# A change to a kernel

A Trainium2 kernel in raw Bass. Each change is traced through the code before it is run; then its result is given, and at the end why.

## The inputs

From the reference program:

~~~python
kernel_name = 'mk_seq_postln_d1_jaxref_r8_7c0e26'
_drawn_inputs = setup_inputs
def setup_inputs(seed: int=0):
    np.random.seed(seed)
    _w = jnp.asarray
    def _L0_attn_setup():
        import jax, jax.numpy as jnp
        import numpy as np
        B, T, D = (1, 256, 512)
        H, G = (32, 8)
        HD = D // H
        REP = H // G
        KV_DIM = 2 * HD * G
        key = jax.random.key(seed)
        k0, k1, k2, k3 = jax.random.split(key, 4)
        x = jax.random.normal(k0, (B, T, D), dtype=jnp.float32)
        Wq = jax.random.normal(k1, (D, D), dtype=jnp.float32) * 0.02
        Wkv = jax.random.normal(k2, (D, KV_DIM), dtype=jnp.float32) * 0.02
        Wo = jax.random.normal(k3, (D, D), dtype=jnp.float32) * 0.02
        bo = jnp.zeros((D,), dtype=jnp.float32)
        return {'x': x, 'Wq': Wq, 'Wkv': Wkv, 'Wo': Wo, 'bo': bo}
    _L0_attn_in = _L0_attn_setup()
    def _L0_ffn_setup():
        import jax, jax.numpy as jnp
        import numpy as np
        B_, S, D_IN, D_OUT = (4, 256, 512, 512)
        N, RANK, ALPHA = (8, 16, 32)
        SCALE = ALPHA / RANK
        key = jax.random.key(seed)
        kx, ka, kb, kw, kbias = jax.random.split(key, 5)
        x = jax.random.normal(kx, (B_, S, D_IN), dtype=jnp.float32)
        lora_A = jax.random.normal(ka, (N, RANK, D_IN), dtype=jnp.float32) * (1.0 / np.sqrt(D_IN))
        lora_B = jax.random.normal(kb, (N, D_OUT, RANK), dtype=jnp.float32) * (1.0 / np.sqrt(RANK))
        W = jax.random.normal(kw, (D_OUT, D_IN), dtype=jnp.float32) * (1.0 / np.sqrt(D_IN))
        bias = jax.random.normal(kbias, (D_OUT,), dtype=jnp.float32) * 0.01
        lora_weights = jnp.full((N,), 1.0 / N, dtype=jnp.float32)
        return {'x': x, 'lora_A': lora_A, 'lora_B': lora_B, 'W': W, 'bias': bias, 'lora_weights': lora_weights}
    _L0_ffn_in = _L0_ffn_setup()
    _d = {'L0_attn_x': _L0_attn_in['x'], 'L0_attn_Wq': _L0_attn_in['Wq'], 'L0_attn_Wkv': _L0_attn_in['Wkv'], 'L0_attn_Wo': _L0_attn_in['Wo'], 'L0_attn_bo': _L0_attn_in['bo'], 'L0_ffn_lora_A': _L0_ffn_in['lora_A'], 'L0_ffn_lora_B': _L0_ffn_in['lora_B'], 'L0_ffn_W': _L0_ffn_in['W'], 'L0_ffn_bias': _L0_ffn_in['bias'], 'L0_ffn_lora_weights': _L0_ffn_in['lora_weights']}
    _x0 = _d['L0_attn_x']
    _d['L0_attn_x'] = jax.random.normal(jax.random.fold_in(jax.random.key(seed), 1), (1, 1024, 512), dtype=_x0.dtype)
    del _x0
    return _d
def setup_inputs(seed=0):
    import zlib
    import numpy as np
    out = dict(_drawn_inputs(seed))
    spreads = {'L0_attn_bo': (0.0, 0.1), 'L0_ffn_lora_weights': (0.125, 0.2)}
    factors = {'L0_attn_Wq': 8.0, 'L0_attn_Wkv': 3.362, 'L0_attn_Wo': 3.759, 'L0_ffn_bias': 8.0}
    for name, (base, spread) in spreads.items():
        noise = np.random.default_rng([zlib.crc32(name.encode()), seed]).standard_normal(out[name].shape)
        drawn = base * np.exp(spread * noise) if base else spread * noise
        out[name] = jnp.asarray(drawn.astype(out[name].dtype))
    for name, factor in factors.items():
        out[name] = (out[name] * factor).astype(out[name].dtype)
    return out
~~~

## The kernel

This version passes the check below. Parts that the changes do not touch are left out, as marked.

~~~python
import numpy as np
import concourse.bass as bass
from concourse import mybir
from contextlib import ExitStack
F32 = mybir.dt.float32
F32R = mybir.dt.float32r
BF16 = mybir.dt.bfloat16
ACT = mybir.ActivationFunctionType
ALU = mybir.AluOpType
AX = mybir.AxisListType.X
P = 128
LOWEST = -3.0e38
# ... lines 13 to 15 left out
def postln_kernel(nc, x, wq, wkv, wo, bo, lora_a, lora_b, w, bias, lora_w, out):
    _, T, D = x.shape
    N_LORA, RANK, _ = lora_a.shape
    HD = 16
    H = D // HD
    G = wkv.shape[1] // (2 * HD)
    REP = H // G
    NC = D // P
# ... lines 24 to 26 left out
    KD = G * HD
    HC = P // HD
    SCALE = 1.0 / HD ** 0.5
    LORA_SCALE = ALPHA / RANK
    assert KD == P and N_LORA * RANK == P and D == HT == 512 and REP == 4 and NC == TB == 4
# ... lines 32 to 34 left out
    NU = 2 * G
    CYCLES = [(u, s, p) for u in range(NU) for s in range(2) for p in range(2 * (u // G) + s + 1)]
    FIRST = [CYCLES.index((u, 0, 0)) for u in range(NU)]
    NCYC = len(CYCLES)
    LEAD = 3
    SLOTS = 5
    NP_BUF = 3
    def half_of(u):
        return u // G
# ... lines 44 to 50 left out
    def pieces(cyc):
        first = [(0, range(0, 2), 0), (0, range(2, 4), 0)]
        return first + ([(1, range(0, 4), P)] if on_diagonal(cyc) else [(1, heads, 0) for _, heads, _ in first])
    def last_of(u, s):
        return CYCLES.index((u, s, 2 * half_of(u) + s))
# ... lines 56 to 61 left out
    CHUNKS = []
# ... lines 63 to 66 left out
            CHUNKS += [(u, qb, 1, heads) for heads in heads_in_banks((qb + 1) * P)]
    UNIT_CHUNKS = [sum(1 for ch in CHUNKS if ch[0] < u) for u in range(NU + 1)]
    def chunk_cost(ch):
        _, qb, own, heads = ch
        if not own:
            return 65 + HT
        return len(heads) * (80 + (qb + 1) * P)
    COST = [0]
# ... lines 75 to 81 stand in the diff
        SCORE_BANKS.append(SCORE_BANKS[-1] + len(pieces(c)))
# ... lines 83 to 89 stand in the diff
    LATER = [("Q", 1, c) for c in range(NC)] + [("bT", 0, 0)] + [("WE", 0, c) for c in range(NC)]
    JOBS += LATER
    JOB = {job: n for n, job in enumerate(JOBS)}
    RING = 4
    BLOCK_CYCLES = 2 * (2 + 1 + 4)
    BY_ACT = ("V", "VT")
    PROJ = [j for j in JOBS if j[0] in ("K", "Q")]
    PROJ_A = sum(1 for j in JOBS[:NJOB_A] if j in PROJ)
    def chunks_of_job(n, part):
        before, due = PLAN_A[n - 1][1] if n else 0, PLAN_A[n][1]
        a, b = (before + (max(before, due) - before) * p // 3 for p in (part, part + 1))
        return range(a, b)
    def nth(job, kinds):
        return sum(1 for j in JOBS[:JOB[job] + 1] if j[0] in kinds)
    DVE_KINDS = ("xT", "K", "Q", "bT", "WE")
    HIGH_KINDS = ("xT", "K", "Q", "WE")
    STEPS = [(kind, b, 0) for b in range(TB) for kind in ("T1a", "T1b", "T2", "WO", "T3", "FF")]
    FILL = dict(zip((2, 5, 8, 11, 13, 14, 17, 20, 22), LATER))
    for n, job in enumerate(STEPS):
        b, k = divmod(n, 6)
        at = ((0, 2, 5, 7, 10, 13) if b < TB - 1 else (0, 1, 3, 6, 9, 11))[k]
        FILL[FIRST[G] + BLOCK_CYCLES * b + at] = job
    assert len(FILL) == len(LATER + STEPS) and max(FILL) < NCYC - 2 and not set(FILL) & set(ROWS_AT)
    assert list(FILL) == sorted(FILL)
    POOL_AT = {c + 1: [("low", PROJ.index(job))] for c, job in FILL.items() if job in PROJ}
    for b in range(TB):
        POOL_AT.setdefault(3 * b + 7, []).append(("x", b))
        POOL_AT.setdefault(3 * b + 14, []).append(("wo", b))
        POOL_AT.setdefault(FIRST[G] + b, []).append(("x", TB + b))
        c = [c for c, job in FILL.items() if job == ("WO", b, 0)][0] + 2
# ... lines 120 to 125 stand in the diff
    def pe_time(c):
        kind = FILL[c][0] if c in FILL else None
        return HT * len(pieces(c)) * (1 + 1.1) / 2.4 + (PE_FILL.get(kind, 2600) if kind else 0)
    def dve_time(c):
        return DVE_FILL[FILL[c - 1][0]] if c - 1 in FILL else 0
    def level(chunks, cycles):
        total = COST[chunks[-1] + 1] - COST[chunks[0]]
        low, high = 0.0, 9.0
        for _ in range(40):
            ratio = (low + high) / 2
            room = [max(0.0, 1000 * ratio - 0.5 * dve_time(c) + 0.2 * pe_time(c)) for c in cycles]
            low, high = (low, ratio) if sum(room) > total else (ratio, high)
        done, due = 0.0, []
        for r in room:
            done += r
# ... lines 141 to 155 stand in the diff
        return [lot[len(lot) * q // 4:len(lot) * (q + 1) // 4] for q in range(4)]
    MAX_BANKS, ST_BANKS = 3, 3
    PV_BANK, MISC = 6, 7
    def place_banks():
        chunk_bank, chunk_behind, misc_bank, misc_behind = [], [], {}, {}
        user = {bank: None for bank in (*range(MAX_BANKS), MISC)}
        oldest = list(user)
        held, until = None, -1
        def take(bank, who):
            behind, user[bank] = user[bank], who
            oldest.remove(bank)
            oldest.append(bank)
            return behind
        def take_misc(job, cyc):
            late = cyc < 0 or cyc >= FIRST[NU - 1] - 6
            assert not late or held in (None, MISC)
            misc_bank[job] = held if held is not None else MISC if late else oldest[0]
            misc_behind[job] = take(misc_bank[job], job)
            return misc_bank[job], cyc + 1
        def take_chunk(n, bank):
            chunk_bank.append(bank)
            chunk_behind.append(take(bank, n))
        for n in range(DUE[0]):
            take_chunk(n, n % MAX_BANKS)
        held, until = take_misc(("rows", 0, 0), -1)
        for cyc in range(NCYC):
# ... lines 182 to 191 left out
    LONG = ("Q", "WO", "FF")
# ... lines 193 to 199 left out
    TAIL_POOL = [("root", 0), ("bias", 0), ("root", 1), ("bias", 1), ("root", 2), ("root", 3), ("root", 0),
                 ("bias", 2), ("root", 1), ("bias", 3), ("root", 2), ("root", 3)]
# ... lines 202 to 204 left out
    with ctx:
        def sb(name, shape, dt=F32):
            return ctx.enter_context(nc.sbuf_tensor(name, shape, dt))
        def sem(name):
            return ctx.enter_context(nc.semaphore(name))
        WIDE = SCORE_BANKS[rows_cycle(NU - 1) + 1]
        X = sb("X", [P, NT, D])
        RAW = sb("RAW", [P, NU, HT])
        wq_raw = RAW[:, G:G + 4, :]
        w_raw = RAW[:, G:G + 4, :]
        wo_raw = RAW[:, G + 4:G + 8, :]
        XT = sb("XT", [P, 2, NC, T], F32R)
        WE = XT[:, 0, :, 0:D]
        WEL = XT[:, 1, :, 0:D]
        CT = XT[:, :, :, D:D + 2 * P].rearrange("p a c (b t) -> p b a c t", b=2)
        X1T = XT[:, :, :, D + 2 * P:D + 4 * P].rearrange("p a c (b t) -> p b a c t", b=2)
        WQ = sb("WQ", [P, 2, NC, D + 2 * KD], F32R)
        QS = sb("QS", [P, SLOTS, REP, HT], BF16)
        KS = sb("KS", [P, G, T], BF16)
        VX = sb("VX", [P, NT, G, 2 * HD])
        PB = sb("PB", [P, NP_BUF, REP, HT])
        parts = sb("parts", [P, 2, NPART, HT], BF16)
        bias_bc = sb("bias_bc", [P, D])
# ... lines 228 to 232 left out
        coef = sb("coef", [P, N_LORA])
# ... lines 234 to 244 left out
        TC = sb("TC", [P, 9, D])
# ... lines 246 to 249 left out
        a_raw, bT = TC[:, 0, :], TC[:, 8, :]
        b_raw = TC[:, 1, :].rearrange("p (c n r) -> p c n r", c=NC, n=N_LORA)
        wkv_raw = TC[:, 2:4, :].rearrange("p a n -> p (a n)").rearrange("p (c n) -> p c n", c=NC)
        wkv_v = wkv_raw.rearrange("p c (g two d) -> p c two g d", two=2, d=HD)
# ... lines 254 to 257 left out
            return TC[:, 8, :] if n < 2 * TB else RAW[:, n % 4, :]
        norm_order = [(kind, b) for c, (kind, b, _) in FILL.items() if kind in ("WO", "FF")]
        norm_order += [(kind, B0 + i) for kind, i in TAIL if kind in ("WO", "FF")]
        NORM = {job: n for n, job in enumerate(norm_order)}
        PS = ctx.enter_context(nc.psum_tensor("PS", [P, 8, 512], F32))
        scr_q = nc.dram_tensor("scr_q", (2, NC, NPART, P, HT), BF16).ap()
        scr_k = nc.dram_tensor("scr_k", (2, NPART, KD, HT), BF16).ap()
        zeros = sem("zeros")
# ... lines 266 to 277 stand in the diff
        wo_high, wo_split = sem("wo_high"), sem("wo_split")
        rest_split = sem("rest_split")
        parts_ready = sem("parts_ready")
        parts_out = [sem(f"parts_out{b}") for b in range(2)]
        ks_first = sem("ks_first")
        ks_in = [sem(f"ks_in{h}") for h in range(2)]
        qs_in = [sem(f"qs_in{s}") for s in range(SLOTS)]
        max_scores = sem("max_scores")
        max_read = sem("max_read")
        nm_parts = sem("nm_parts")
        nm_turned = sem("nm_turned")
        nm_rows = sem("nm_rows")
        nm_in = sem("nm_in")
        scores = sem("scores")
        probs = sem("probs")
        masked = sem("masked")
        pv_done = sem("pv_done")
        raw_out = sem("raw_out")
        xr_ready = sem("xr_ready")
        dve_step, pool_step = sem("dve_step"), sem("pool_step")
        t1_done, t2_done, wo_done, t3_done, ffn_done = (sem(n) for n in (
            "t1_done", "t2_done", "wo_done", "t3_done", "ffn_done"))
        ctx_ready, ct_hi, ct_ready = sem("ctx_ready"), sem("ct_hi"), sem("ct_ready")
        ln_var, ln_root = sem("ln_var"), sem("ln_root")
        y1_read, x1_ready, x1_hi, x1t_ready = (sem(n) for n in ("y1_read", "x1_ready", "x1_hi", "x1t_ready"))
        x1b_ready, y2_read, out_ready = sem("x1b_ready"), sem("y2_read"), sem("out_ready")
        out_done = [sem(f"out_done{b}") for b in range(2)]
        def score_bank(e):
            return MAX_BANKS + e % ST_BANKS if e < WIDE else (e - WIDE) % (MAX_BANKS + ST_BANKS)
        def job_bank(n):
            return PS[:, 3 + n % RING if n < NJOB_A else MISC_BANK[JOBS[n]], :]
        def freed(job):
            kind, b, _ = job
            if kind == "rows":
                return nm_rows, b + 1
            if kind in ("T1a", "T1b"):
                return ctx_ready, 2 * b + (2 if kind == "T1b" else 1)
            if kind in ("T2", "WO", "T3", "FF"):
                return {"T2": ct_ready, "WO": y1_read, "T3": x1t_ready, "FF": y2_read}[kind], b + 1
            if kind in BY_ACT:
                return v_read, nth(job, BY_ACT)
            return job_freed, nth(job, DVE_KINDS)
        MISC_ORDER = [("rows", 0, 0)] + [FILL[c] if c in FILL else ("rows", ROWS_AT[c], 0)
                                         for c in range(NCYC) if c in FILL or c in ROWS_AT]
        FREED_BY_JOB = set(MISC_ORDER)
        def blocks(bank):
            return bank.rearrange("p (c t) -> p c t", c=NC)
        def wq_part(half, k):
            return WQ[:, half, :, k * P:(k + 1) * P].rearrange("p c (d j) -> p c d j", d=HD)
        def wq_part_raw(k):
            return wq_raw[:, :, k * P:(k + 1) * P].rearrange("p c (j d) -> p c d j", d=HD)
        x_v = x.rearrange("a (h b p) d -> (a h) p b d", h=2, p=P)
        out_v = out.rearrange("a (b p) d -> (a b) p d", p=P)
        block = ctx.enter_context(nc.Block())
        @block.sync
        def _(sp):
# ... lines 334 to 340 stand in the diff
            sp.dma_start(bias_bc[:, :], bias.partition_broadcast(P)).then_inc(bo_in, 16)
            def parts_to_dram(n):
                kind, h, c = PROJ[n]
                sp.wait_ge(parts_ready, n + 1)
                dst = scr_k[h] if kind == "K" else scr_q[h, c]
                sp.dma_start(dst.rearrange("a p t -> p a t"), parts[:, n % 2, :, :])\
                    .then_inc(parts_out[n % 2], 16)
            def parts_landed(n):
                sp.wait_ge(parts_out[n % 2], 16 * (n // 2 + 1))
            def load_keys(h, groups, landed):
                parts_landed(PROJ.index(("K", h, 0)))
                src = scr_k[h].rearrange("a (d g) t -> a d g t", g=G)[:, :, groups, :]
                for k, a in enumerate((0, 0, 0, 1, 1, 2)):
                    sp.dma_start(KS[k * HD:(k + 1) * HD, groups, h * HT:(h + 1) * HT], src[a]).then_inc(landed, 16)
            def load_queries(u):
                h, g = divmod(u, G)
                slot = u % SLOTS
                c, j0 = divmod(g * REP, HC)
                if u >= SLOTS:
                    sp.wait_ge(scores, SCORE_BANKS[FIRST[u - SLOTS + 1]])
                parts_landed(PROJ.index(("Q", h, c)))
                row = 0
                for run in (3, 2, 1):
                    sp.dma_start(QS[row:row + run * HD, slot, :, :],
# ... lines 365 to 367 left out
            def move_maxima(u):
                sp.wait_ge(nm_rows, u + 1)
                for a in range(NPART):
                    sp.dma_start(QS[ROWS + a:ROWS + a + 1, u % SLOTS, :, :], NMR[a * REP:(a + 1) * REP, u % 2, :])\
                        .then_inc(nm_in, 16)
            def store(b):
                sp.wait_ge(out_ready, b + 1)
                sp.dma_start(out_v[b], OUT[b % 2]).then_inc(out_done[b % 2], 16)
            for n in range(PROJ_A):
                if JOB[PROJ[n]] == ROWS0_AFTER + 1:
                    move_maxima(0)
                parts_to_dram(n)
                if n == 1:
                    load_keys(0, slice(0, 2), ks_first)
                    load_queries(0)
                    load_queries(1)
# ... lines 384 to 396 stand in the diff
                if n == 4:
# ... lines 398 to 403 stand in the diff
                    parts_to_dram(PROJ.index(FILL[cyc]))
                if cyc in ROWS_AT:
                    move_maxima(ROWS_AT[cyc])
                if cyc - 1 in FILL and FILL[cyc - 1][0] == "FF":
                    store(FILL[cyc - 1][1])
            for b in range(TB, NT):
                store(b)
            for s in range(2):
                sp.wait_ge(out_done[s], 16 * (NT // 2))
        @block.gpsimd
        def _(pool):
            step = [0]
            def link(ins):
                step[0] += 1
                ins.then_inc(pool_step, 1)
                pool.wait_ge(pool_step, step[0])
# ... lines 420 to 422 left out
            def low_part(n):
# ... lines 424 to 427 left out
            link(nc.gpsimd.memset(ident[:, :], 0.0))
            constant(nc.gpsimd.affine_select(out=ident[:, :], in_=ident[:, :], compare_op=ALU.not_equal, fill=1.0,
                                             base=0, pattern=[[-1, P]], channel_multiplier=1), 1)
            link(nc.gpsimd.memset(mask[:, :], 0.0))
# ... lines 432 to 435 left out
            link(nc.gpsimd.memset(minus_half[:, :], -0.5))
            def wq_low(k):
                pool.wait_ge(wq_high, k + 1)
                nc.gpsimd.tensor_tensor(wq_part(1, k), wq_part_raw(k), wq_part(0, k).bitcast(F32),
                                        ALU.subtract).then_inc(wq_split, 1)
            wq_low(0)
            wq_low(1)
            wq_low(2)
            wq_low(3)
            constant(nc.gpsimd.memset(VX[:, :, :, HD:2 * HD], 1.0), 5)
# ... lines 446 to 457 stand in the diff
            def split_wo(c):
                pool.wait_ge(wo_high, c + 1)
                nc.gpsimd.tensor_tensor(WQ[:, 1, c, 0:D], wo_raw[:, c, :], WQ[:, 0, c, 0:D].bitcast(F32),
                                        ALU.subtract).then_inc(wo_split, 1)
            roots = [0]
            def root():
                n = roots[0]
                roots[0] += 1
                pool.wait_ge(ln_var, n + 1)
                s = slice(n % 4, n % 4 + 1)
                link(nc.gpsimd.tensor_scalar(mv[:, n % 4, 1:2], mv[:, n % 4, 1:2], EPS, None, ALU.add))
                link(nc.gpsimd.tensor_tensor(rstd[:, s], mv[:, n % 4, 1:2], minus_half[:, 0:1], ALU.pow))
                nc.gpsimd.tensor_scalar(shift[:, s], mv[:, n % 4, 0:1], rstd[:, s], -1.0, ALU.mult, ALU.mult)                    .then_inc(ln_root, 1)
            def add_bias(b):
# ... lines 472 to 475 left out
            for cyc in range(NCYC):
                if on_diagonal(cyc):
                    for k, (_, heads, _) in enumerate(pieces(cyc)):
                        pool.wait_ge(probs, SCORE_BANKS[cyc] + k + 1)
                        blk = PB[:, cyc % NP_BUF, k, :].rearrange("p (j t) -> p j t", j=len(heads))[:, :, 0:P]
                        nc.gpsimd.affine_select(out=blk, in_=blk, compare_op=ALU.is_ge, fill=0.0, base=0,
                                                pattern=[[0, len(heads)], [1, P]], channel_multiplier=-1)\
                            .then_inc(masked, 1)
# ... lines 484 to 490 stand in the diff
                else:
                    add_bias(B0 + i)
        @block.scalar
        def _(act):
            def act_job(n):
                kind, h, c = JOBS[n]
                if kind == "bT":
                    return
                act.wait_ge(job_done, n + 1)
                if kind == "V":
                    nc.scalar.activation(vT, job_bank(n), ACT.Copy).then_inc(v_read, 1)
                elif kind == "VT":
                    nc.scalar.activation(VX[:, h * TB:(h + 1) * TB, :, 0:HD],
                                         job_bank(n).rearrange("p (b g d) -> p b g d", b=TB, d=HD), ACT.Copy)\
                        .then_inc(v_read, 1)
                elif kind == "xT":
                    half = slice(h * HT, (h + 1) * HT)
                    nc.scalar.activation(XT[:, 0, c, half], job_bank(n), ACT.Copy).then_inc(act_copied, 1)
                elif kind == "WE":
                    nc.scalar.activation(WE[:, c, :], job_bank(n), ACT.Copy).then_inc(act_copied, 1)
                else:
                    m = PROJ.index((kind, h, c))
                    if m >= 2:
                        act.wait_ge(parts_out[m % 2], 16 * (m // 2))
                    nc.scalar.activation(parts[:, m % 2, 0, :], job_bank(n), ACT.Copy).then_inc(act_copied, 1)
            def middle_part(n):
                act.wait_ge(*freed(PROJ[n]))
                nc.scalar.activation(parts[:, n % 2, 1, :], rest[:, n % 2, :], ACT.Copy).then_inc(rest_split, 1)
            def turn_rows(u):
# ... lines 520 to 522 left out
                nc.scalar.activation(NMR[0:NPART * REP, u % 2, :], PS[0:NPART * REP, MISC_BANK["rows", u, 0], :],
                                     ACT.Copy)\
                    .then_inc(nm_rows, 1)
            def evacuate(u, s):
                act.wait_ge(pv_done, last_of(u, s) + 1)
                if u >= G + 4:
                    act.wait_ge(wo_split, NC)
                cols = slice(s * HQ, (s + 1) * HQ)
                nc.scalar.activation(RAW[:, u, cols], PS[:, PV_BANK, cols], ACT.Copy).then_inc(raw_out, 1)
            def context_high(b, bank):
# ... lines 533 to 535 left out
                nc.scalar.activation(CT[:, b % 2, 0, :, :], blocks(PS[:, bank, :]), ACT.Copy).then_inc(ct_hi, 1)
            def x1_high(b, bank):
# ... lines 538 to 540 left out
                nc.scalar.activation(X1T[:, b % 2, 0, :, :], blocks(PS[:, bank, :]), ACT.Copy).then_inc(x1_hi, 1)
            def scaled(result, n, ready):
                s = slice(n % 4, n % 4 + 1)
                act.wait_ge(ln_root, n + 1)
                nc.scalar.activation(result, Y(n), ACT.Identity, bias=shift[:, s], scale=rstd[:, s])                    .then_inc(ready, 1)
            def first_norm(b):
                if b >= 2:
                    act.wait_ge(x1b_ready, b - 1)
                    act.wait_ge(t3_done, b - 1)
                scaled(X1[b % 2], NORM["WO", b], x1_ready)
            def second_norm(b):
                if b >= 2:
# ... lines 553 to 559 stand in the diff
                act.wait_ge(job_done, JOB[("Q", 1, NC - 1)] + 1)
                nc.scalar.activation(WQ[:, 0, c, 0:D], wo_raw[:, c, :], ACT.Copy).then_inc(wo_high, 1)
            for n in range(NJOB_A):
                act_job(n)
                if JOBS[n] in PROJ:
# ... lines 565 to 570 stand in the diff
                    wq_high_half(1)
                if n == NC + 1:
                    wq_high_half(2)
                    wq_high_half(3)
                if n == ROWS0_AFTER:
                    turn_rows(0)
            for cyc in range(NCYC):
                if cyc >= NP_BUF:
# ... lines 579 to 581 left out
                for k in range(len(pieces(cyc))):
                    e = SCORE_BANKS[cyc] + k
                    act.wait_ge(scores, e + 1)
                    nc.scalar.activation(PB[:, cyc % NP_BUF, k, :], PS[:, score_bank(e), :], ACT.Exp, scale=SCALE)\
                        .then_inc(probs, 1)
                    kind, b, _ = FILL.get(cyc - 2, ("", 0, 0))
# ... lines 588 to 591 left out
                kind, b, _ = job = FILL.get(cyc, ("", 0, 0))
                if job in JOB:
                    act_job(JOB[job])
                if FILL.get(cyc - 1) in PROJ:
                    middle_part(PROJ.index(FILL[cyc - 1]))
                if kind == "T2":
                    context_high(b, MISC_BANK[job])
                if kind == "T3":
                    x1_high(b, MISC_BANK[job])
                if cyc in ROWS_AT:
                    turn_rows(ROWS_AT[cyc])
                if cyc in WO_HIGH_AT:
                    wo_high_half(WO_HIGH_AT.index(cyc))
# ... lines 605 to 615 left out
        def _(dve):
            step = [0]
            def link(ins):
                step[0] += 1
                ins.then_inc(dve_step, 1)
                dve.wait_ge(dve_step, step[0])
            def chunk_max(n):
# ... lines 623 to 640 left out
                if n + 1 == UNIT_CHUNKS[u + 1]:
                    finish_maxima(u)
            def finish_maxima(u):
                par = u % 2
                dve.wait_ge(max_read, UNIT_CHUNKS[u + 1])
                link(nc.vector.tensor_reduce(NM[:, par, :, :], MX[:, par, :, :, :], AX, ALU.max, negate=True))
                if u >= 2:
                    dve.wait_ge(nm_turned, u - 1)
                link(nc.vector.tensor_copy(NMP[:, par, :, 0, :], NM[:, par, :, :]))
                link(nc.vector.tensor_tensor(NM2[:, par, :, :], NM[:, par, :, :], NMP[:, par, :, 0, :],
                                             ALU.subtract))
                link(nc.vector.tensor_copy(NMP[:, par, :, 1, :], NM2[:, par, :, :]))
                nc.vector.tensor_tensor(NMP[:, par, :, 2, :], NM2[:, par, :, :], NMP[:, par, :, 1, :],
                                        ALU.subtract).then_inc(nm_parts, 1)
            def dve_job(n):
                kind, h, c = JOBS[n]
# ... lines 657 to 661 left out
                else:
                    dve.wait_ge(act_copied, nth(JOBS[n], HIGH_KINDS))
                if kind == "xT":
                    half = slice(h * HT, (h + 1) * HT)
                    nc.vector.tensor_tensor(XT[:, 1, c, half], bank, XT[:, 0, c, half].bitcast(F32),
                                            ALU.subtract).then_inc(job_freed, 1)
                elif kind in ("K", "Q"):
                    m = PROJ.index((kind, h, c))
# ... lines 670 to 672 left out
                    if m < 2:
                        dve.wait_ge(rest_split, m + 1)
                        dve.wait_ge(*freed(JOBS[n]))
                        nc.vector.tensor_tensor(parts[:, s, 2, :], rest[:, s, :], parts[:, s, 1, :], ALU.subtract)\
                            .then_inc(parts_ready, 1)
                elif kind == "bT":
                    nc.vector.tensor_scalar(bT, bank, LORA_SCALE, None, ALU.mult).then_inc(job_freed, 1)
                elif kind == "WE":
                    nc.vector.tensor_tensor(WEL[:, c, :], bank, WE[:, c, :].bitcast(F32), ALU.subtract)\
                        .then_inc(job_freed, 1)
            def normalise_context(b, k, bank):
# ... lines 684 to 688 left out
                link(nc.vector.reciprocal(rec[:, n % 4, :], heads[:, :, HD]))
                nc.vector.tensor_tensor(CTX[b % 2][:, k * D // 2:(k + 1) * D // 2].rearrange("p (h d) -> p h d", d=HD),
                                        heads[:, :, 0:HD], rec[:, n % 4, :].unsqueeze(2)
                                        .broadcast_to([P, H // 2, HD]), ALU.mult).then_inc(ctx_ready, 1)
# ... lines 693 to 701 left out
            def y_free(n):
                m = n - 1 if n < 2 * TB else n - 4
                if m >= 0 and (n < 2 * TB or m >= 2 * TB):
                    dve.wait_ge(x1_ready, sum(1 for kind, _ in norm_order[:m + 1] if kind == "WO"))
                    dve.wait_ge(out_ready, sum(1 for kind, _ in norm_order[:m + 1] if kind == "FF"))
            def moments(n):
# ... lines 708 to 711 left out
                link(nc.vector.bn_stats(stats[:, s, :], Y(n)))
# ... lines 713 to 728 left out
            for n in range(NJOB_A):
                for part in range(3):
                    if part == 2:
                        dve_job(n)
                    for k in chunks_of_job(n, part):
                        if k == 0:
                            dve.wait_ge(consts, 3)
                        chunk_max(k)
                if n == NC - 1:
# ... lines 738 to 744 stand in the diff
                              for a in range(2))
                    nc.vector.tensor_tensor(lo, wkv_v[:, :, 1, :, :], hi.bitcast(F32), ALU.subtract)\
                        .then_inc(wv_split, 1)
            for cyc in range(NCYC):
                kind, b, _ = job = FILL.get(cyc - 1, ("", 0, 0))
                if kind in ("T1a", "T1b"):
                    normalise_context(b, int(kind == "T1b"), MISC_BANK[job])
                if kind == "WO":
                    first_residual(b, MISC_BANK[job])
                if kind == "FF":
                    second_residual(b, MISC_BANK[job])
                for q, lot in enumerate(chunks_of_cycle(cyc)):
                    for n in lot:
                        chunk_max(n)
                    if q == 0:
                        if job in JOB:
                            dve_job(JOB[job])
                        if kind == "T2":
                            context_low(b, MISC_BANK[job])
                        if kind == "T3":
                            x1_low(b, MISC_BANK[job])
# ... lines 766 to 778 left out
        def _(pe):
            def was_read(user):
                if user in FREED_BY_JOB:
                    pe.wait_ge(*freed(user))
                elif user is not None:
                    pe.wait_ge(max_read, user + 1)
            def chunk_scores(n):
                u, qb, own, heads = CHUNKS[n]
                h, g = divmod(u, G)
                if n == UNIT_CHUNKS[u]:
# ... lines 789 to 793 left out
                    if u == G:
# ... lines 795 to 813 left out
            def halves(bank, lhs, rhs, part, parts):
                terms = [(c, a, b) for c in range(NC) for a, b in ((0, 0), (0, 1), (1, 0))]
# ... lines 816 to 819 left out
            def pe_job(n, part, parts=3):
                kind, h, c = JOBS[n]
                bank = job_bank(n)
                half = slice(h * HT, (h + 1) * HT)
                if part == 0:
                    if n >= NJOB_A:
                        was_read(MISC_BEHIND[JOBS[n]])
                    elif n >= RING:
                        pe.wait_ge(*freed(JOBS[n - RING]))
# ... lines 829 to 834 left out
                elif kind in ("K", "V", "Q"):
                    if part == 0:
                        pe.wait_ge(*{"K": (wk_split, 1), "V": (wv_split, 1), "Q": (wq_split, c + 1)}[kind])
                        pe.wait_ge(*freed(("xT", h, NC - 1)))
                    col = {"K": D, "V": D + KD, "Q": c * P}[kind]
                    last = halves(bank, lambda a, cc: WQ[:, a, cc, col:col + P],
                                  lambda a, cc: XT[:, a, cc, half], part, parts)
                elif kind == "VT":
                    if part == 0:
                        pe.wait_ge(*freed(("V", h, 0)))
                    for b in share(part, parts, TB):
                        last = nc.tensor.transpose(bank[:, b * P:(b + 1) * P], vT[:, b * P:(b + 1) * P], ident[:, :])
                elif kind == "bT":
                    if part == 0:
                        pe.wait_ge(b_scaled, NC)
                    for cc in share(part, parts, NC):
                        last = nc.tensor.transpose(bank[:, cc * P:(cc + 1) * P],
# ... lines 852 to 858 stand in the diff
                        if k == 0:
                            last = nc.tensor.matmul(bank, a_raw[:, c * P:(c + 1) * P], bT, start=True, stop=False)
                        else:
                            last = nc.tensor.matmul(bank[:, o * P:(o + 1) * P], w_raw[:, o, c * P:(c + 1) * P],
                                                    ident[:, :], start=False, stop=(o == NC - 1))
                if part == parts - 1:
                    last.then_inc(job_done, 1)
            def pe_step(kind, b, bank, part, parts=3):
                h, qb = divmod(b, TB)
                bank = PS[:, bank, :]
                if kind in ("T1a", "T1b"):
                    g0 = 4 * int(kind == "T1b")
                    if part == 0:
                        pe.wait_ge(raw_out, 2 * (h * G + g0 + 3) + qb // 2 + 1)
                    for g in share(part, parts, 4):
                        last = nc.tensor.transpose(bank[:, g * P:(g + 1) * P],
                                                   RAW[:, h * G + g0 + g, qb * P:(qb + 1) * P], ident[:, :])
                    done = t1_done
                elif kind in ("T2", "T3"):
# ... lines 878 to 880 left out
                    for c in share(part, parts, NC):
# ... lines 882 to 884 left out
                elif kind == "WO":
                    if part == 0:
                        pe.wait_ge(ct_ready, b + 1)
                        pe.wait_ge(wo_split, NC)
                    last = halves(bank, lambda a, c: CT[:, b % 2, a, c, :], lambda a, c: WQ[:, a, c, 0:D],
                                  part, parts)
                    done = wo_done
                else:
                    if part == 0:
                        pe.wait_ge(x1t_ready, b + 1)
                        pe.wait_ge(*freed(("WE", 0, NC - 1)))
# ... lines 896 to 900 left out
            def run_idle(count):
                for _ in range(count):
                    nc.tensor.matmul(PS[:, MISC, :], Z[:, 0:P], Z[:, :], start=True, stop=True)
            pe.wait_ge(zeros, 1)
            run_idle(9)
            pe.wait_ge(consts, 1)
            for n in range(NJOB_A):
                for part in range(3):
# ... lines 909 to 919 stand in the diff
                kind, b, _ = job = FILL[cyc]
                long = kind in LONG
                if not long and head % 2 == 0:
                    return
                part, parts = (head, REP) if long else (head // 2, 2)
                if job in JOB:
                    pe_job(JOB[job], part, parts)
                else:
                    if part == 0:
                        was_read(MISC_BEHIND[job])
                    pe_step(kind, b, MISC_BANK[job], part, parts)
            def accumulate(cyc):
                u, s, p = CYCLES[cyc]
# ... lines 933 to 938 stand in the diff
                    width = HQ - skip
                    for n, j in enumerate(heads):
                        last = nc.tensor.matmul(PS[32 * j:32 * j + 32, PV_BANK, s * HQ + skip:(s + 1) * HQ],
                                                VX[:, key_blocks(cyc)[i], u % G, :],
                                                PB[:, cyc % NP_BUF, k, n * width:(n + 1) * width],
                                                start=(p == 0 and i == 0), stop=(on_diagonal(cyc) and i == 1))
                last.then_inc(pv_done, 1)
            def piece_scores(cyc, k):
                u, s, _ = CYCLES[cyc]
# ... lines 948 to 954 stand in the diff
                elif e >= WIDE:
                    pe.wait_ge(probs, WIDE)
                elif e >= ST_BANKS:
                    pe.wait_ge(probs, e - ST_BANKS + 1)
                nc.tensor.matmul(PS[:, score_bank(e), :], KS[0:NROW, u % G, kb * P:(kb + 1) * P],
                                 QS[0:NROW, u % SLOTS, heads[0]:heads[-1] + 1, s * HQ + skip:(s + 1) * HQ],
                                 start=True, stop=True).then_inc(scores, 1)
# ... lines 962 to 968 stand in the diff
                    for n in lot:
                        chunk_scores(n)
                    if j < len(pieces(cyc)):
                        piece_scores(cyc, j)
                    filler(cyc, j)
                if cyc:
                    accumulate(cyc - 1)
                if cyc in ROWS_AT:
                    turn_maxima(ROWS_AT[cyc])
            accumulate(NCYC - 1)
            pe.wait_ge(max_read, len(CHUNKS))
            pe.wait_ge(probs, SCORE_BANKS[NCYC])
            pe.wait_ge(*freed(MISC_ORDER[-1]))
            for kind, i in TAIL:
# ... lines 983 to 991 left out
                if kind in ("T2", "T3") and i >= 2:
                    pe.wait_ge(*freed((kind, b - 2, 0)))
                if kind == "T3" and i < 2:
                    pe.wait_ge(*freed(("T2", b + 2, 0)))
                if kind == "WO" and i >= 2:
                    pe.wait_ge(*freed((kind, b - 2, 0)))
# ... lines 998 to 1004 left out
def kernel(**inputs):
# ... lines 1006 to 1011 left out
    for name in _INS:
        a = _np.ascontiguousarray(inputs[name])
        arrays[f"in_{name}_dram"] = a
        args.append(nc.dram_tensor(f"in_{name}_dram", a.shape, _mybir.dt.from_np(a.dtype), kind="ExternalInput").ap())
    for i, (shape, dtype) in enumerate(_OUTS):
        dt = _mybir.dt.from_np(_np.dtype(dtype))
        args.append(nc.dram_tensor(f"out_{i}_dram", shape, dt, kind="ExternalOutput").ap())
# ... lines 1019 to 1022 left out
~~~

## The check

Each version is built for the chip and then run in the instruction-level simulator with its race detector on. The run must end, and the outputs must be finite and agree with the reference within bounds. A version can fail by a data race, a semaphore race, a deadlock, NaN or inf, wrong values, a read of memory that it has not written, or a refusal by the build. The simulator fills memory that was never written with NaN and refuses most reads of bytes that still belong to an earlier tile.

## Change 1, to the kernel above

~~~diff
--- before.py
+++ after.py
@@ -75,7 +75,7 @@
     for ch in CHUNKS:
         COST.append(COST[-1] + chunk_cost(ch))
     def rows_cycle(u):
-        return FIRST[u] - LEAD if u else -1
+        return (FIRST[u] - (LEAD if u > 1 else 2)) if u else -1
     ROWS_AT = {rows_cycle(u): u for u in range(1, NU)}
     SCORE_BANKS = [0]
     for c in range(NCYC):
@@ -83,7 +83,7 @@
     PLAN_A = [(("xT", 0, c), 0) for c in range(NC)]
     PLAN_A += [(("K", 0, 0), 0), (("Q", 0, 0), 0), (("V", 0, 0), 0), (("Q", 0, 1), 0), (("VT", 0, 0), 0)]
     PLAN_A += [(("xT", 1, c), 0) for c in range(NC)]
-    PLAN_A += [(("Q", 0, 2), 5), (("K", 1, 0), 11), (("V", 1, 0), 15), (("Q", 0, 3), 20), (("VT", 1, 0), 22)]
+    PLAN_A += [(("Q", 0, 2), 5), (("K", 1, 0), 11), (("V", 1, 0), 13), (("Q", 0, 3), 15), (("VT", 1, 0), 16)]
     JOBS = [job for job, _ in PLAN_A]
     NJOB_A = len(JOBS)
     ROWS0_AFTER = 15
@@ -120,6 +120,8 @@
         while on_diagonal(c):
             c += 1
         POOL_AT.setdefault(c, []).append(("bias", b))
+    LORA_AT, W_AT, SCALE_AT = (1, 2, 4, 5), (7, 10), 7
+    POOL_AT.setdefault(SCALE_AT, []).append(("lora", 0))
     WO_HIGH_AT = [3 * c + 13 for c in range(NC)]
     PE_FILL = {"T1a": 520, "T1b": 520, "T2": 520, "T3": 520, "bT": 520, "WE": 1700}
     DVE_FILL = {"T1a": 700, "T1b": 700, "T2": 600, "T3": 600, "bT": 600, "WE": 600, "Q": 950, "WO": 1850, "FF": 1850}
@@ -141,15 +143,14 @@
             due.append(sum(1 for n in chunks if COST[n + 1] - COST[chunks[0]] <= done + 1))
         due[-1] = len(chunks)
         return [chunks[0] + d for d in due]
-    START_UNITS = 2
     TURN = FIRST[G] - LEAD
-    DUE = [UNIT_CHUNKS[START_UNITS]]
-    DUE += level(range(UNIT_CHUNKS[START_UNITS], UNIT_CHUNKS[G + 1]), range(TURN))
+    DUE = [PLAN_A[-1][1]]
+    DUE += level(range(DUE[0], UNIT_CHUNKS[G + 1]), range(TURN))
     for u in range(G + 1, NU):
         DUE += level(range(UNIT_CHUNKS[u], UNIT_CHUNKS[u + 1]), range(FIRST[u - 1] - LEAD, FIRST[u] - LEAD))
     DUE += [len(CHUNKS)] * (NCYC + 1 - len(DUE))
     for u in range(1, NU):
-        for c in range(rows_cycle(u), NCYC):
+        for c in range(rows_cycle(u) + (u == 1), NCYC):
             DUE[c] = max(DUE[c], UNIT_CHUNKS[u + 1])
     def chunks_of_cycle(c):
         lot = range(DUE[c], DUE[c + 1])
@@ -266,12 +267,14 @@
         x_in = [[sem(f"x_in{h}{c}") for c in range(NC)] for h in range(2)]
         wkv_in, wq_in, ab_in, w_in, wo_in, bo_in = (sem(n) for n in (
             "wkv_in", "wq_in", "ab_in", "w_in", "wo_in", "bo_in"))
+        wq_rest_in = sem("wq_rest_in")
         consts = sem("consts")
         job_done = sem("job_done")
         job_freed = sem("job_freed")
         v_read = sem("v_read")
         act_copied = sem("act_copied")
         wk_split = sem("wk_split")
+        wk_high = sem("wk_high")
         wv_high, wv_split = sem("wv_high"), sem("wv_split")
         wq_high, wq_split = sem("wq_high"), sem("wq_split")
         b_scaled = sem("b_scaled")
@@ -334,7 +337,9 @@
             for c in range(NC):
                 sp.dma_start(X[:, 0:TB, c * P:(c + 1) * P], x_v[0][:, :, c * P:(c + 1) * P]).then_inc(x_in[0][c], 16)
             sp.dma_start(wkv_raw, wkv.rearrange("(c p) n -> p c n", p=P)).then_inc(wkv_in, 16)
-            sp.dma_start(wq_raw, wq.rearrange("(c p) n -> p c n", p=P)).then_inc(wq_in, 16)
+            wq_v = wq.rearrange("(c p) n -> p c n", p=P)
+            sp.dma_start(wq_raw[:, :, 0:P], wq_v[:, :, 0:P]).then_inc(wq_in, 16)
+            sp.dma_start(wq_raw[:, :, P:D], wq_v[:, :, P:D]).then_inc(wq_rest_in, 16)
             for c in range(NC):
                 sp.dma_start(X[:, TB:NT, c * P:(c + 1) * P], x_v[1][:, :, c * P:(c + 1) * P]).then_inc(x_in[1][c], 16)
             sp.dma_start(bo_bc, bo.partition_broadcast(P)).then_inc(bo_in, 16)
@@ -384,13 +389,6 @@
                     load_keys(0, slice(2, G), ks_in[0])
                 if n == 2:
                     sp.dma_start(wo_raw, wo.rearrange("(c p) n -> p c n", p=P)).then_inc(wo_in, 16)
-                    sp.wait_ge(wq_split, NC)
-                    sp.dma_start(w_raw, w.rearrange("(c p) n -> p c n", p=P)).then_inc(w_in, 16)
-                    sp.dma_start(a_raw, lora_a.rearrange("n r d -> (n r) d")).then_inc(ab_in, 16)
-                    for c in range(NC):
-                        sp.dma_start(b_raw[:, c, :, :], lora_b[:, c * P:(c + 1) * P, :]
-                                     .rearrange("n p r -> p n r")).then_inc(ab_in, 16)
-                    sp.dma_start(coef[:, :], lora_w.partition_broadcast(P)).then_inc(ab_in, 16)
                 if n == 3:
                     load_queries(2)
                     load_queries(3)
@@ -398,6 +396,17 @@
                     load_queries(4)
             load_keys(1, slice(0, G), ks_in[1])
             for cyc, (u, s, p) in enumerate(CYCLES):
+                if cyc in LORA_AT:
+                    c = LORA_AT.index(cyc)
+                    sp.dma_start(b_raw[:, c, :, :], lora_b[:, c * P:(c + 1) * P, :]
+                                 .rearrange("n p r -> p n r")).then_inc(ab_in, 16)
+                if cyc == LORA_AT[0]:
+                    sp.dma_start(coef[:, :], lora_w.partition_broadcast(P)).then_inc(ab_in, 16)
+                    sp.dma_start(a_raw, lora_a.rearrange("n r d -> (n r) d")).then_inc(ab_in, 16)
+                if cyc in W_AT:
+                    sp.wait_ge(wq_split, NC)
+                    c = slice(2 * W_AT.index(cyc), 2 * W_AT.index(cyc) + 2)
+                    sp.dma_start(w_raw[:, c, :], w.rearrange("(c p) n -> p c n", p=P)[:, c, :]).then_inc(w_in, 16)
                 if cyc == FIRST[u] and 1 <= u and u + SLOTS - 1 < NU:
                     load_queries(u + SLOTS - 1)
                 if FILL.get(cyc) in PROJ:
@@ -446,12 +455,13 @@
             constant(nc.gpsimd.memset(KS[ROWS:NROW, :, :].rearrange("p g t -> p (g t)").bitcast(F32), ONE_ONE), 6)
             for n in range(2, PROJ_A):
                 low_part(n)
-            pool.wait_ge(ab_in, 16 * (NC + 2))
-            for c in range(NC):
-                nc.gpsimd.tensor_tensor(b_raw[:, c, :, :], b_raw[:, c, :, :],
-                                        coef[:, :].unsqueeze(2).broadcast_to([P, N_LORA, RANK]),
-                                        ALU.mult).then_inc(b_scaled, 1)
             pool.wait_ge(bo_in, 32)
+            def scale_lora(_):
+                pool.wait_ge(ab_in, 16 * (NC + 2))
+                for c in range(NC):
+                    nc.gpsimd.tensor_tensor(b_raw[:, c, :, :], b_raw[:, c, :, :],
+                                            coef[:, :].unsqueeze(2).broadcast_to([P, N_LORA, RANK]),
+                                            ALU.mult).then_inc(b_scaled, 1)
             def residual_input(b):
                 pool.wait_ge(job_done, JOB[("xT", 1, NC - 1)] + 1)
                 nc.gpsimd.tensor_tensor(X[:, b, :], X[:, b, :], bo_bc, ALU.add).then_inc(xr_ready, 1)
@@ -484,7 +494,7 @@
                 if cyc - 1 in FILL and FILL[cyc - 1][0] in ("WO", "FF"):
                     root()
                 for job in POOL_AT.get(cyc, []):
-                    {"low": low_part, "x": residual_input, "wo": split_wo, "bias": add_bias}[job[0]](job[1])
+                    {"low": low_part, "lora": scale_lora, "x": residual_input, "wo": split_wo, "bias": add_bias}[job[0]](job[1])
             for kind, i in TAIL_POOL:
                 if kind == "root":
                     root()
@@ -553,7 +563,7 @@
                     act.wait_ge(out_done[b % 2], 16 * (b // 2))
                 scaled(OUT[b % 2], NORM["FF", b], out_ready)
             def wq_high_half(k):
-                act.wait_ge(wq_in, 16)
+                act.wait_ge(wq_rest_in if k else wq_in, 16)
                 nc.scalar.activation(wq_part(0, k), wq_part_raw(k), ACT.Copy).then_inc(wq_high, 1)
             def wo_high_half(c):
                 act.wait_ge(wo_in, 16)
@@ -565,6 +575,9 @@
                     middle_part(PROJ.index(JOBS[n]))
                 if n == NC - 1:
                     act.wait_ge(wkv_in, 16)
+                    nc.scalar.activation(WQ[:, 0, :, D:D + KD].rearrange("p c (d g) -> p c d g", g=G),
+                                         wkv_v[:, :, 0, :, :].rearrange("p c g d -> p c d g"), ACT.Copy)\
+                        .then_inc(wk_high, 1)
                     nc.scalar.activation(WQ[:, 0, :, D + KD:D + 2 * KD].rearrange("p c (g d) -> p c g d", d=HD),
                                          wkv_v[:, :, 1, :, :], ACT.Copy).then_inc(wv_high, 1)
                     wq_high_half(0)
@@ -738,7 +751,7 @@
                     dve.wait_ge(wkv_in, 16)
                     keys = wkv_v[:, :, 0, :, :].rearrange("p c g d -> p c d g")
                     hi, lo = (WQ[:, a, :, D:D + KD].rearrange("p c (d g) -> p c d g", g=G) for a in range(2))
-                    link(nc.vector.tensor_copy(hi, keys))
+                    dve.wait_ge(wk_high, 1)
                     nc.vector.tensor_tensor(lo, keys, hi.bitcast(F32), ALU.subtract).then_inc(wk_split, 1)
                     dve.wait_ge(wv_high, 1)
                     hi, lo = (WQ[:, a, :, D + KD:D + 2 * KD].rearrange("p c (g d) -> p c g d", d=HD)
@@ -852,7 +865,7 @@
                                                    b_raw[:, cc, :, :].rearrange("p n r -> p (n r)"), ident[:, :])
                 elif kind == "WE":
                     if part == 0:
-                        pe.wait_ge(w_in, 16)
+                        pe.wait_ge(w_in, 32)
                         pe.wait_ge(*freed(("bT", 0, 0)))
                     for k in share(part, parts, 1 + NC):
                         o = k - 1
@@ -909,11 +922,12 @@
                     pe_job(n, part)
                     for k in chunks_of_job(n, part):
                         chunk_scores(k)
+                if n == NC - 1:
+                    run_idle(8)
                 if n == ROWS0_AFTER:
                     turn_maxima(0)
-            for job in JOBS[NJOB_A - RING:NJOB_A]:
-                pe.wait_ge(*freed(job))
             pe.wait_ge(consts, 6)
+            FIRST_BEHIND = {3 + n % RING: JOBS[n] for n in range(NJOB_A - RING, NJOB_A)}
             def filler(cyc, head):
                 if cyc not in FILL:
                     return
@@ -933,6 +947,8 @@
                 if on_diagonal(cyc):
                     pe.wait_ge(masked, 3 * sum(1 for c in LAST_OF if c <= cyc))
                 pe.wait_ge(probs, SCORE_BANKS[cyc + 1])
+                if cyc == 0:
+                    pe.wait_ge(*freed(FIRST_BEHIND[PV_BANK]))
                 if p == 0 and u + s:
                     pe.wait_ge(raw_out, 2 * u + s)
                 for k, (i, heads, skip) in enumerate(pieces(cyc)):
@@ -948,7 +964,9 @@
                 i, heads, skip = pieces(cyc)[k]
                 kb = key_blocks(cyc)[i]
                 e = SCORE_BANKS[cyc] + k
-                if WIDE <= e < WIDE + MAX_BANKS:
+                if e < ST_BANKS:
+                    pe.wait_ge(*freed(FIRST_BEHIND[score_bank(e)]))
+                elif WIDE <= e < WIDE + MAX_BANKS:
                     pe.wait_ge(max_read, len(CHUNKS))
                 elif e >= WIDE + MAX_BANKS + ST_BANKS:
                     pe.wait_ge(probs, e - MAX_BANKS - ST_BANKS + 1)
@@ -962,7 +980,7 @@
             for cyc, (u, _, _) in enumerate(CYCLES):
                 if cyc == 0:
                     pe.wait_ge(nm_rows, 1)
-                    run_idle(16)
+                    run_idle(4)
                 if cyc == FIRST[u]:
                     pe.wait_ge(nm_in, 16 * NPART * (u + 1))
                 for j, lot in enumerate(chunks_of_cycle(cyc)):
~~~

### Trace

1. The hunks in order.
- `rows_cycle(1)` changes from `FIRST[1] - 3` = 0 to 1. This moves `ROWS_AT` and the bank plan.
- `PLAN_A` dues become 5, 11, 13, 15, 16 for the last five jobs.
- `LORA_AT`, `W_AT` and `SCALE_AT` are new, and `POOL_AT[7]` gains "lora".
- `DUE[0]` becomes 16, and the unit 1 floor starts two cycles later.
- Semaphores `wq_rest_in` and `wk_high` are added.
- The wq load is split in two.
- The w, lora and coef loads move into the cycle loop, with w in two DMAs.
- The Pool scaling moves to cycle 7.
- ACT writes the K high part instead of DVE.
- PE waits `w_in` 32.
- `run_idle(8)` is added after job 3, and the idle run at cycle 0 shrinks to 4.
- Four drain waits on PE are replaced by per-bank waits through `FIRST_BEHIND`.

2. Cycle numbering. A unit of half 0 has 1+2 = 3 cycles and a unit of half 1 has 3+4 = 7, so `FIRST[8]` = 24 and `NCYC` = 80. Rows now fall at 1, 3, 6, 9, 12, 15, 18, 21, 28 and so on. The early `FILL` cycles are 2, 5, 8, 11, 13, 14, 17, 20, 22. Cycle 1 is free, so `not set(FILL) & set(ROWS_AT)` holds.

3. Are unit 1's maxima complete when `turn_maxima(1)` runs at the end of cycle 1? A half-0 unit has 1+2+4+4 = 11 chunks, which makes `UNIT_CHUNKS[2]` = 22. The floor `range(rows_cycle(u) + (u == 1), NCYC)` starts at 2, so `DUE[2]` >= 22, and cycle 1 runs `range(DUE[1], DUE[2])`. Chunk 21 is therefore issued on PE and reduced on DVE in cycle 1 or earlier. On PE the turn comes after those chunks. For unit 2 the floor stays `DUE[3]` >= 33, met by the end of cycle 2. Unit 0 ends at chunk 10, inside job 14 (due 11), and its turn follows job 15.

4. `DUE` length and joins: 1 + 21 entries, up to index 21 = `TURN`. The next level begins at `FIRST[8] - 3` = 21, so no index is skipped. Chunks of job 17 end at 16, and `level` starts at `DUE[0]` = 16. No chunk is lost or issued twice. `place_banks` covers the first 16 with `n % MAX_BANKS`, reading the same `DUE[0]`.

5. Could a chunk need queries that SP has not loaded? Units 0 to 4 are loaded in the startup loop. Unit 5 is loaded at cycle 3, and its first chunk is 55. From 16, level adds roughly four to five a cycle, and the floors give 44 at `DUE[6]` and 55 at `DUE[9]`, so chunk 55 is well after cycle 3. Starting from 16 instead of 22 only delays the early chunks.

6. `nm_in` is shared by units. Can unit 2's DMAs meet unit 1's wait of 96 at cycle 3? `move_maxima(2)` waits `nm_rows` 3, which needs `turn_maxima(2)` at the end of PE cycle 3, after PE has passed the 96. Likewise unit 1's rows are turned at the end of cycle 1, after the 48 wait at cycle 0. The counts cannot mix.

7. Does rows(1) at cycle 1 followed by Q at cycle 2 lock up? If the same bank is held, `was_read` for Q waits `nm_rows` 2. ACT supplies it at the end of its cycle 1, from PE work already issued. PE runs `accumulate(0)` before that turn. The ACT evacuation schedule and the hold-release lines of `place_banks` are left out; the printed rows at 12 followed by bT at 13 have the same adjacency. Reuse of a bank takes its wait from `MISC_BEHIND`, built from the same tables. Nothing printed closes a cycle.

8. Removed PE drain. Jobs 14..17 use banks 3 + n%4: K(1) in 5, V(1) in 6, Q(0,3) in 3, VT(1) in 4. Cycle 0 is diagonal, with three pieces e = 0, 1, 2 in banks 3, 4, 5; each waits `freed(FIRST_BEHIND[score_bank(e)])`. Bank 6 is first written by `accumulate(0)`, which waits `freed` of V(1). For K and Q, `job_freed` follows DVE's `act_copied` wait, so both readers of the bank are finished.

9. The drain also covered data: VX of half 1 is written by VT(1). Piece e = 1 waits VT(1)'s `v_read`, and PE is in order thereafter. Constants still come under `consts` 6. Chunks of cycle 0 ahead of piece 0 use only banks 0..2 and 7, none of which belongs to the ring.

10. The idle matmuls write bank 7 from `Z`. `run_idle(8)` comes after job 3, while rows(0) enters bank 7 only after job 15, on the same engine. At cycle 0, `pe.wait_ge(nm_rows, 1)` precedes `run_idle(4)`, so ACT has read bank 7. `zeros` was awaited earlier.

11. K weights. ACT waits `wkv_in` 16, writes high and increments `wk_high`. DVE waits `wkv_in` and `wk_high` 1 before reading `hi` for `lo`, then increments `wk_split`. PE's K job waits `wk_split`, which transitively covers high. The ACT operand has three free dimensions (c 4, d 16, g 8) in SBUF, ending in F32R as the V copy does. DVE's `link` counts itself, so one fewer link breaks no value.

12. wq split. `wq_high_half(0)` reads columns 0:128 and waits `wq_in` 16; k = 1..3 read 128:512 and wait `wq_rest_in` 16. Each semaphore carries one DMA, so 16 means fully landed. Pool reads raw behind `wq_high`, hence behind the landing.

13. w load. It overwrites RAW[G:G+4], where wq lay. `sp.wait_ge(wq_split, NC)` precedes both pieces, and by then ACT and Pool have read every column group. Slices are 0:2 at cycle 7 and 2:4 at cycle 10, two DMAs, total 32. PE waits 32 at cycle 14, the full total, so mixed increments from two DMAs in flight do not matter.

14. Lora loads. b pieces go at 1, 2, 4, 5, with coef and a at 1: six DMAs, 96 = `16 * (NC + 2)`, again a full total. a_raw in TC[0] and b_raw in TC[1] do not meet wkv in TC[2:4]. Pool scales at cycle 7, after low parts at 3 and 6, and SP reaches cycle 5 without needing Pool's cycle 7. `scale_lora` is defined before the loop and takes one argument. PE's bT at 13 waits `b_scaled` 4. WE reads a_raw after `freed(bT)`, which descends from `ab_in` 96.

15. Could SP stall before w? Its cycles 2 and 5 wait `parts_ready` for Q jobs, whose low parts sit at Pool cycles 3 and 6. These need neither w nor lora. Cycle 6 waits `nm_rows` 4, produced by cycle-6 work. Pool's scaling at 7 waits only loads already issued, and PE first needs w at 14, after SP cycle 10. No cycle of waits appears.

16. Weighing. No fault was found. The riskiest new access is the first write of banks 3 to 6 after startup without the drain, closed by `pe.wait_ge(*freed(FIRST_BEHIND[score_bank(e)]))` and the `PV_BANK` wait in `accumulate`. The residual risk lies in the hidden bank-placement and evacuation lines around rows(1) at cycle 1. The forecast is a pass.

Verdict before the run: it passes the check (chance of passing: 88 in 100).

### Result

The version passed the check.

## Why change 1 passed

A near version failed with a data race:

~~~text
PsumBankConflict: PSUM bank conflict (core 0): PE WRITE(PS) and the earlier Activation READ(PS) both use PSUM bank 7, partitions 0-31, and nothing orders them: the earlier instruction is Activation instruction #28 and engine PE is only synchronized with Activation instructions through #27.
Prior Instruction I-721 : ACT Activation wait:S[nm_turned]>=1 out=[dt.bfloat16@NMR_set:[[1024, 12], [1, 512]]] in=[dt.float32@PS_set+3584:[[4096, 12], [1, 512]], 0, 1, 0] func=ActivationFunctionType.Copy  update:S[nm_rows]++1
[cut]
~~~

From that version to this one:

~~~diff
--- before.py
+++ after.py
@@ -76,5 +76,5 @@
         COST.append(COST[-1] + chunk_cost(ch))
     def rows_cycle(u):
-        return FIRST[u] - LEAD if u else -1
+        return (FIRST[u] - (LEAD if u > 1 else 2)) if u else -1
     ROWS_AT = {rows_cycle(u): u for u in range(1, NU)}
     SCORE_BANKS = [0]
@@ -144,13 +144,12 @@
         due[-1] = len(chunks)
         return [chunks[0] + d for d in due]
-    START_UNITS = 2
     TURN = FIRST[G] - LEAD
     DUE = [PLAN_A[-1][1]]
-    DUE += level(range(UNIT_CHUNKS[START_UNITS], UNIT_CHUNKS[G + 1]), range(TURN))
+    DUE += level(range(DUE[0], UNIT_CHUNKS[G + 1]), range(TURN))
     for u in range(G + 1, NU):
         DUE += level(range(UNIT_CHUNKS[u], UNIT_CHUNKS[u + 1]), range(FIRST[u - 1] - LEAD, FIRST[u] - LEAD))
     DUE += [len(CHUNKS)] * (NCYC + 1 - len(DUE))
     for u in range(1, NU):
-        for c in range(rows_cycle(u), NCYC):
+        for c in range(rows_cycle(u) + (u == 1), NCYC):
             DUE[c] = max(DUE[c], UNIT_CHUNKS[u + 1])
     def chunks_of_cycle(c):
@@ -981,4 +980,5 @@
             for cyc, (u, _, _) in enumerate(CYCLES):
                 if cyc == 0:
+                    pe.wait_ge(nm_rows, 1)
                     run_idle(4)
                 if cyc == FIRST[u]:
~~~

Bank 7 is the place most easily broken. `run_idle` writes `PS[:, MISC, :]`, and `turn_rows(0)` has ACT read the turned maxima of unit 0 from the same bank, because `take_misc(("rows", 0, 0), -1)` gives `MISC`. At cycle 0 `pe.wait_ge(nm_rows, 1)` stands before `run_idle(4)`, so that ACT read is complete first.

The near version lacks this wait. Its message names the Activation that waits `S[nm_turned]>=1` and updates `S[nm_rows]`, which is `turn_rows(0)`, against a PE write of bank 7. PE is ordered only through Activation #27, while the read is #28. The message does not name the PE write, but the code leaves only the first matmul of `run_idle(4)`: after `turn_maxima(0)`, jobs 16 and 17 write banks 3 and 4 and their chunks write banks 0 to 2, so the idle run is the next write of bank 7. The rule is in the message and in the Trainium skill's PSUM page: two engines on one bank and quadrant must be ordered.

The removed drain is replaced bank by bank. Pieces 0 to 2 wait `freed(FIRST_BEHIND[score_bank(e)])` for banks 3, 4 and 5, and `accumulate(0)` waits for bank 6. Those waits cover the last four startup jobs. The moved loads are awaited at full totals: `w_in` 32 and `ab_in` 96.

On a chip. No chip run of this version is shown, and a pass in the simulator leaves that open.

The trace in hindsight. Step 10 decided the place that the near version breaks: it put ACT's read of bank 7 before `run_idle(4)` through `pe.wait_ge(nm_rows, 1)`. Step 16 ranked the removed drain as the riskiest access instead; steps 8 and 9 close it. Step 7 rested partly on the omitted bank-placement and evacuation lines. The pass settles that doubt for the simulator only. Recounted: `NCYC` 80, `UNIT_CHUNKS[2]` 22, startup jobs 14 to 17 in banks 5, 6, 3 and 4, and six lora DMAs giving 96.

To carry over. When startup drains are removed or idle matmuls resized, list every PSUM bank that PE writes next, the idle writes included, and find the wait on the last reader of each bank.
